# A change to a kernel

A Trainium2 kernel in Tile for eight cores. Each change is traced through the code before it is run; then its result is given, and at the end why.

## The inputs

From the reference program:

~~~python
kernel_name = 'mk_flamingo_gated_d1_seqx_r8_1554b9'
~~~

The reference program's inputs, by name, type and shape, before any split over the cores:

~~~text
x: bfloat16 [64, 64, 256]
ctx_2048: bfloat16 [64, 64, 256]
g_xattn: bfloat16 [1]
g_ffn: bfloat16 [1]
L0_ffn_w_router: bfloat16 [256, 16]
L0_ffn_w_gate: bfloat16 [16, 256, 128]
L0_ffn_w_up: bfloat16 [16, 256, 128]
L0_ffn_w_down: bfloat16 [16, 128, 256]
L0_ffn_w_sh_gate: bfloat16 [256, 704]
L0_ffn_w_sh_up: bfloat16 [256, 704]
L0_ffn_w_sh_down: bfloat16 [704, 256]
L0_ffn_w_sh_expert_gate: bfloat16 [256, 1]
~~~

## The kernel

This version passes the check below. Lines that stand in the diff are not repeated here, as marked.

~~~python
import numpy as np
import ml_dtypes
from concourse import mybir
from concourse.libnrt import (
    PhysicalAddress,
    get_dma_mask_from_physical,
)
BF = mybir.dt.bfloat16
F32 = mybir.dt.float32
ACTF = mybir.ActivationFunctionType
ALU = mybir.AluOpType
AX = mybir.AxisListType
# ... lines 13 to 23 stand in the diff
    q = p % 64
    k = np.arange(64)
    c[:, 256:320] = np.where(k[None, :] > q[:, None], -200.0, 0.0)
# ... lines 27 to 33 stand in the diff
    out = outs[0][:, :, :]
# ... lines 35 to 47 stand in the diff
        cc = es.enter_context(
            tc.collective(
                replica_groups=[list(range(8))], shared_outs=[land[:]], sems=3
            )
# ... lines 52 to 72 stand in the diff
            in_=ins["L0_ffn_w_router"].rearrange("(p k) e -> p k e", k=2),
        )
        nc.sync.dma_start(
            out=wr[:, :, 16:17],
            in_=ins["L0_ffn_w_sh_expert_gate"].rearrange("(p k) e -> p k e", k=2),
        )
        wg = cp.tile([128, 16, 2, 128], BF, name="wg")
        wu = cp.tile([128, 16, 2, 128], BF, name="wu")
        wd = cp.tile([128, 16, 256], BF, name="wd")
        wsg = cp.tile([128, 2, 768], BF, name="wsg")
        wsu = cp.tile([128, 2, 768], BF, name="wsu")
        wsd = cp.tile([128, 6, 256], BF, name="wsd")
        gv = ins["L0_ffn_w_gate"].rearrange("e (p k) f -> p e k f", k=2)
        uv = ins["L0_ffn_w_up"].rearrange("e (p k) f -> p e k f", k=2)
        dv = ins["L0_ffn_w_down"].rearrange("e f h -> f e h")
        wsdv = ins["L0_ffn_w_sh_down"]
        for c in range(4):
            s = slice(4 * c, 4 * c + 4)
            nc.sync.dma_start(out=wg[:, s], in_=gv[:, s])
            nc.sync.dma_start(out=wu[:, s], in_=uv[:, s])
        nc.sync.dma_start(
            out=wsg[:, :, 0:704],
            in_=ins["L0_ffn_w_sh_gate"].rearrange("(p k) f -> p k f", k=2),
        )
        nc.sync.dma_start(
            out=wsu[:, :, 0:704],
            in_=ins["L0_ffn_w_sh_up"].rearrange("(p k) f -> p k f", k=2),
        )
        for c in range(2):
            s = slice(8 * c, 8 * c + 8)
            nc.sync.dma_start(out=wd[:, s], in_=dv[:, s])
        nc.sync.dma_start(
# ... lines 105 to 114 stand in the diff
        nc.scalar.activation(warm[:], mhalf[:], ACTF.Exp)
        vd = cp.tile([128, 8, 8, 2, 17], BF, name="vd")
        nc.gpsimd.memset(vd[:], 0.0)
        for d in range(2):
            ps = slice(64 * d, 64 * d + 64)
            nc.gpsimd.memset(vd[ps, :, :, d, 16:17], 1.0)
        nc.vector.memset(wsg[:, :, 704:768], 0.0)
        nc.vector.memset(wsu[:, :, 704:768], 0.0)
        nc.vector.memset(wsd[64:128, 5, :], 0.0)
        hm32 = cp.tile([128, 4], F32, name="hm32")
# ... lines 125 to 371 stand in the diff
        for ep in range(8):
            groups.append([(wg[:, e], wu[:, e], wd[:, e, :], e) for e in (2 * ep, 2 * ep + 1)])
        for sp in range(3):
            grp = []
            for s in (2 * sp, 2 * sp + 1):
                fs = slice(128 * s, 128 * s + 128)
# ... lines 378 to 429 stand in the diff
                rank = arm.logical % 8
                base = arm.logical - rank
                if rank != 0:
                    ph = logical_to_phys(base, arm.node_id_4)
                    pa = PhysicalAddress.from_phys(ph, node_id=arm.node_id_4)
                    cc.remote_dma(
                        land[:, rank, ts, :],
                        ob[:, ts, :],
                        remote_sem=cc.sems[idx],
                        pid=pa.pnc,
                        routing_id=pa.rid,
                        dma_engine_mask=get_dma_mask_from_physical(arm.pa.phys, ph),
                    )
                else:
                    if idx == 0:
                        cc.wait_entry_barrier(synchronizes=[land[:]])
                    total = 0
                    for r in range(1, 8):
                        ps = logical_to_phys(base + r, arm.node_id_4)
                        total += bin(
                            get_dma_mask_from_physical(ps, arm.pa.phys)
                        ).count("1")
                    nc.sync.dma_start(out=outv[:, 0, ts, :], in_=ob[:, ts, :])
                    cc.wait_inc(cc.sems[idx], total, acquire=[land[:, :, ts, :]])
                    if n == 1:
                        nc.sync.dma_start(
                            out=outv[:, 1:8, t0, :], in_=land[:, 1:8, t0, :]
                        )
                    else:
                        for t in range(t0, t0 + n):
# ... lines 460 to 512 stand in the diff
    from concourse.libnrt import logical_to_physical_core_id
    return logical_to_physical_core_id(lg, node, trn_type="TRN2")
~~~

## The check

Each version is built for the chip and then run in the instruction-level simulator with its race detector on. The run must end, and the outputs must be finite and agree with the reference within bounds. A version can fail by a data race, a semaphore race, a deadlock, NaN or inf, wrong values, a read of memory that it has not written, or a refusal by the build. The simulator fills memory that was never written with NaN and refuses most reads of bytes that still belong to an earlier tile. Tile gives a tile its slot at its first write; tiles of one tag take their slots in the order in which the code first writes them, while other ready work may be reordered; a deadlock over slots is found when the kernel is built. The race detector takes semaphore waits and drains, with what follows from them, as order. Queue order serves between TensorE's matmuls and transposes, except in the row-tile case below; on another engine it does not order a compute instruction's write after an earlier compute instruction's read, whatever the distance. It also counts as data races, when nothing orders them, two engines on one PSUM bank and 32-partition quadrant, reads included; two matmuls from different row tiles of one tiling mode into one bank and quadrant; and two Pool instructions in which different Q7 cores both read or both write the same 16 partitions, the cores being counted from each operand's start partition. A wait on an engine's compute instruction covers its earlier compute instructions. Most reads of SBUF or PSUM bytes last written under another tensor's name are refused, padding included.

## Change 1, to the kernel above

~~~diff
--- before.py
+++ after.py
@@ -13,11 +13,34 @@
 ENG = mybir.EngineType
 NT = 4
 NH = 2
+ORDER = """
+tm0 bn0 bn1 kt0 sm0 ag0 ag1 kT0@a bn3 sm1 eps0 km0@v kt1 pw1_0 kt3 kT1@a kT3@a bn2 kt2
+ap1_0 km3@g kT2@a ag2 ag3 qt0 ap1_1 eps1 qT0@a km1@v qt1 ss0 qT1@a tt0 mxa0 ss1 pw1_1
+tgx mxb0 V3 ap1_3 nt0 tgf mxa1 sm3 V0 nm0@a qt3 ts0 mxb1 qT3@a V1 ss3 ex0 ap1_2 km2@g
+nt1 qt2 mxa3 tm1 nm1@a tt1 qT2@a mxb3 ts1 av0 ex1 sm2 rc0 nt3 V2 ss2 mu0 nm3@a tm3 mxa2
+ad0@g av1 tt3 rc1 ts3 b2_0 tm2 mu1 ex3 tt2 mxb2 ad1@g g2_0 nt2 e2_0 b2_1 av3 pw0 nm2@a
+g2_1 rc3 ts2 e2_1 l2_0 pw1 ex2 mu3 ht0 l2_1 ad3@g hc0@v ht1 av2 hc1@v b2_3 lo0 gu0_8 rc2
+g2_3 lc0@v mu2 e2_3 ad2@g gu0_0 si0_8 pw3 b2_2 a1_0_8 gu0_6 si0_0 g2_2 l2_3 e2_2 a1_0_0
+lo1 gu0_4 pw2 si0_6 lc1@a l2_2 R0_5 R0_1 gu0_7 a1_0_6 si0_4 R0_2 R0_3 a1_0_4 R0_6@g ht2
+R0_4 gu0_9 si0_7 R0_8 hc2@v R0_7 a1_0_7 lo2 ht3 si0_9 gu0_10 R0_9 hc3@v lc2@a R0_10
+a1_0_9 lo3 gu1_2 R0_11 si0_10 R0_16 lc3@v R0_12 R1_1 R1_5 R0_13 R1_3 a1_0_10 R0_14@g
+R1_4 gu1_8 si1_2 R1_8 R1_2 R1_16 R0_15 R1_6@g a1_1_2 gu1_9 si1_8 R0_17 R1_9 R1_7 R1_10
+a1_1_8 gu1_1 si1_9 R1_11 R1_12 a1_1_9 cp0 gu1_5 si1_1 R1_13 R1_14@g ct0@a a1_1_1 gu1_3
+si1_5 R1_15 R1_17 a1_1_5 gu1_6 si1_3 a1_1_3 gu1_10 si1_6 a1_1_6 gu0_5 si1_10 a1_1_10
+gu0_1 si0_5 a2_0_0@g a1_0_5 gu0_2 si0_1 a2_0_4@g a1_0_1 gu1_7 si0_2 a2_0_1@g a1_0_2 cp1
+accB0 gu0_3 si1_7 a2_0_6@v a2_0_7@g a2_0_5@v a1_1_7 gu1_0 si0_3 ct1@v a2_0_2@g a2_0_10@v
+a2_0_9@v accA dn0_1 si1_0 a1_0_3 dn0_4 a1_1_0 a2_0_3@g dn0_6 a2_0_8@v dn0_0 dn0_9 dn0_5
+dn0_7 dn0_10 dn0_8 a2_1_1@v a2_1_0@g dn0_2 dn1_0_1 dn0_3 a2_1_3@v a2_1_2@g dn1_0_0 finA
+dn1_0_3 gu1_4 a2_1_7@v a2_1_9@g a2_1_6@v a2_1_10@v dn1_0_7 si1_4 dn1_0_6 a2_1_8@v
+a2_1_5@g dn1_0_2 dn1_0_9 a1_1_4 dn1_0_10 dn1_0_8 a2_1_4@g accB1 dn1_1_1 dn1_1_8 dn1_0_5
+dn1_1_5 dn1_1_7 dn1_0_4 dn1_1_4 finB0 dn1_1_3 dn1_1_10 dn1_1_9 dn1_1_2 dn1_1_6 dn1_1_0
+finB1
+"""
 def input_shard_spec():
     b = ("core_a", "core_b", "hbm")
     return {"x": (b, None, None), "ctx_2048": (b, None, None)}
 def _consts():
-    c = np.zeros((128, 340), np.float32)
+    c = np.zeros((128, 404), np.float32)
     c[:, 0:128] = np.eye(128)
     c[:, 128:256] = 200.0 * np.eye(128)
     p = np.arange(128)
@@ -27,7 +50,13 @@
     for j in range(4):
         c[:, 320 + j] = ((p % 64) // 16 == j).astype(np.float32)
     c[:, 324:340] = np.arange(16)[None, :]
+    c[:, 340:404] = np.where(q[:, None] > k[None, :], -200.0, 0.0)
     return c.astype(ml_dtypes.bfloat16)
+def _selectors():
+    c = np.zeros((128, 8, 64), np.float32)
+    for r in range(2):
+        c[64 * r + np.arange(8), np.arange(8), :] = 1.0
+    return c.reshape(128, 512).astype(ml_dtypes.bfloat16)
 def kernel(tc, ins, outs):
     nc = tc.nc
     ins = {k: v[tuple(slice(None) for _ in v.shape)] for k, v in ins.items()}
@@ -35,13 +64,14 @@
     x = ins["x"].flatten_outer_dims()
     ctx = ins["ctx_2048"].flatten_outer_dims()
     consts = nc.inline_tensor(_consts(), name="attn_consts")
+    selectors = nc.inline_tensor(_selectors(), name="attn_selectors")
     from contextlib import ExitStack
     with ExitStack() as es:
         cp = es.enter_context(tc.sbuf_pool(name="const", bufs=1))
-        wp = es.enter_context(tc.sbuf_pool(name="work", bufs=3))
-        ap_ = es.enter_context(tc.sbuf_pool(name="act", bufs=4))
-        a1p = es.enter_context(tc.sbuf_pool(name="act1", bufs=12))
-        a2p = es.enter_context(tc.sbuf_pool(name="act2", bufs=14))
+        wp = es.enter_context(tc.sbuf_pool(name="work", bufs=4))
+        ap_ = es.enter_context(tc.sbuf_pool(name="act", bufs=6))
+        a1p = es.enter_context(tc.sbuf_pool(name="act1", bufs=22))
+        a2p = es.enter_context(tc.sbuf_pool(name="act2", bufs=22))
         ps_sc = es.enter_context(tc.psum_pool(name="ps_sc", bufs=3))
         ps_w = es.enter_context(tc.psum_pool(name="ps_w", bufs=2))
         land = cp.tile([128, 8, NT, 256], BF, name="land")
@@ -52,21 +82,24 @@
         )
         xt = cp.tile([128, NT, 256], BF, name="xt")
         kt_in = cp.tile([128, NT, 256], BF, name="kt_in")
-        cst = cp.tile([128, 340], BF, name="cst")
+        cst = cp.tile([128, 404], BF, name="cst")
         xv = x.rearrange("(t p) d -> p t d", p=128)
         cv = ctx.rearrange("(t p) d -> p t d", p=128)
+        nc.scalar.dma_start(out=cst[:], in_=consts[:, :])
         nc.sync.dma_start(out=xt[:, 0:2, :], in_=xv[:, 0:2, :])
-        nc.scalar.dma_start(out=cst[:], in_=consts[:, :])
         nc.sync.dma_start(out=kt_in[:, 0:2, :], in_=cv[:, 0:2, :])
         nc.sync.dma_start(out=xt[:, 2:4, :], in_=xv[:, 2:4, :])
         nc.sync.dma_start(out=kt_in[:, 2:4, :], in_=cv[:, 2:4, :])
         vraw = cp.tile([128, 8, 256], BF, name="vraw")
         cb_v = ctx.rearrange("(b k) d -> k b d", k=64)
         for d in range(2):
-            nc.scalar.dma_start(out=vraw[64 * d : 64 * d + 64, :, :], in_=cb_v)
+            nc.sync.dma_start(out=vraw[64 * d : 64 * d + 64, :, :], in_=cb_v)
+        sel = cp.tile([128, 8, 64], BF, name="sel")
+        nc.scalar.dma_start(out=sel[:].rearrange("p a k -> p (a k)"), in_=selectors[:, :])
         gx = cp.tile([128, 1], BF, name="gx")
         gf = cp.tile([128, 1], BF, name="gf")
         nc.sync.dma_start(out=gx[:], in_=ins["g_xattn"].unsqueeze(0).to_broadcast([128, 1]))
+        nc.sync.dma_start(out=gf[:], in_=ins["g_ffn"].unsqueeze(0).to_broadcast([128, 1]))
         wr = cp.tile([128, 2, 17], BF, name="wr")
         nc.sync.dma_start(
             out=wr[:, :, 0:16],
@@ -105,10 +138,12 @@
             out=wsd[:, 0:5, :], in_=wsdv[0:640, :].rearrange("(t p) h -> p t h", p=128)
         )
         nc.sync.dma_start(out=wsd[0:64, 5, :], in_=wsdv[640:704, :])
-        nc.sync.dma_start(out=gf[:], in_=ins["g_ffn"].unsqueeze(0).to_broadcast([128, 1]))
         ident = cst[:, 0:128]
         ident200 = cst[:, 128:256]
         maskneg = cst[:, 256:320]
+        masknegT = cst[:, 340:404]
+        zz = cp.tile([128, 512], BF, name="zz")
+        nc.vector.memset(zz[:], 0.0)
         mhalf = cp.tile([128, 2], F32, name="mhalf")
         nc.vector.memset(mhalf[:], -0.5)
         warm = cp.tile([128, 2], F32, name="warm")
@@ -125,247 +160,370 @@
         nc.vector.tensor_copy(hm32[:], cst[:, 320:324])
         iota = cp.tile([128, 16], F32, name="iota")
         nc.gpsimd.tensor_copy(iota[:], cst[:, 324:340])
-        def build_v(b2):
-            bs = slice(2 * b2, 2 * b2 + 2)
-            for d in range(2):
-                ps = slice(64 * d, 64 * d + 64)
-                nc.gpsimd.tensor_copy(
-                    vd[ps, bs, :, d, 0:16],
-                    vraw[ps, bs, :].rearrange("p b (m d e) -> p b m d e", d=2, e=16)[
-                        :, :, :, d, :
-                    ],
-                )
         tgx = cp.tile([128, 1], F32, name="tgx")
         tgf = cp.tile([128, 1], F32, name="tgf")
         x1 = cp.tile([128, NT, 256], F32, name="x1")
         hT = cp.tile([128, NH, 2, 256], BF, name="hT")
         lg = cp.tile([128, NT, 17], F32, name="lg")
-        def moments(src, mv, var):
-            st = wp.tile([128, 6], F32, name="st")
-            nc.vector.bn_stats(st[:], src)
-            nc.vector.bn_aggr(mv, st[:])
-            nc.vector.tensor_scalar(var, mv[:, 1:2], 1e-5, None, ALU.add)
-        st_ = [dict() for _ in range(NT)]
-        def ln1(t0):
-            mv = wp.tile([128, 2, 2], F32, name="mva")
-            rs = wp.tile([128, 2], F32, name="rsa")
-            for i in range(2):
-                moments(xt[:, t0 + i, :], mv[:, i], rs[:, i : i + 1])
-            nc.gpsimd.tensor_tensor(rs[:], rs[:], mhalf[:], ALU.pow)
-            for i in range(2):
-                hn = wp.tile([128, 256], BF, name="hn")
-                nc.gpsimd.tensor_scalar(
-                    hn[:],
-                    xt[:, t0 + i, :],
+        nmxs = [cp.tile([128, 2, 64], BF, name=f"nmx{t}") for t in range(NT)]
+        for t in range(NT):
+            (nc.vector if t < 2 else nc.gpsimd).memset(nmxs[t][:], 0.0)
+        cb = [cp.tile([128, 17, 256], BF, name=f"cb{h}") for h in range(NH)]
+        V, P, A = nc.vector, nc.gpsimd, nc.scalar
+        step = {}
+        T = {}
+        def on(*names):
+            def reg(f):
+                for n in names:
+                    step[n] = f
+                return f
+            return reg
+        def copy(eng, dst, src):
+            if eng is A:
+                A.copy(dst, src)
+            else:
+                eng.tensor_copy(dst, src)
+        def attention(t):
+            h, i = t // 2, t % 2
+            qsl = [slice(0, 64), slice(64, 128)]
+            @on(f"bn{t}")
+            def _(e):
+                if i == 0 or ("st", h) not in T:
+                    T["st", h] = wp.tile([128, 2, 6], F32, name="sta")
+                    T["mv", h] = wp.tile([128, 2, 2], F32, name="mva")
+                    T["rs", h] = wp.tile([128, 2], F32, name="rsa")
+                V.bn_stats(T["st", h][:, i], xt[:, t, :])
+            @on(f"ag{t}")
+            def _(e):
+                V.bn_aggr(T["mv", h][:, i], T["st", h][:, i])
+            if i == 1:
+                @on(f"eps{h}")
+                def _(e):
+                    V.tensor_scalar(T["rs", h][:], T["mv", h][:, :, 1], 1e-5, None, ALU.add)
+                @on(f"pw1_{h}")
+                def _(e):
+                    P.tensor_tensor(T["rs", h][:], T["rs", h][:], mhalf[:], ALU.pow)
+            @on(f"kt{t}")
+            def _(e):
+                T["kps", t] = ps_w.tile([128, 2, 128], BF, name="kps", tag="w")
+                for g in range(2):
+                    nc.tensor.transpose(
+                        T["kps", t][:, g, :], kt_in[:, t, 128 * g : 128 * g + 128], ident
+                    )
+            @on(f"kT{t}")
+            def _(e):
+                T["kT", t] = wp.tile([128, 2, 128], BF, name="kT")
+                copy(e, T["kT", t][:], T["kps", t][:])
+            @on(f"km{t}")
+            def _(e):
+                kT = T["kT", t]
+                km = T["km", t] = wp.tile([128, 4, 2, 128], BF, name="km")
+                if e is V:
+                    for j in range(4):
+                        V.tensor_scalar(km[:, j], kT[:], hm32[:, j : j + 1], None, ALU.mult)
+                else:
+                    e.tensor_tensor(
+                        km[:].rearrange("p j g k -> p j (g k)"),
+                        kT[:]
+                        .rearrange("p g k -> p (g k)")
+                        .unsqueeze(1)
+                        .to_broadcast([128, 4, 256]),
+                        cst[:, 320:324].unsqueeze(2).to_broadcast([128, 4, 256]),
+                        ALU.mult,
+                    )
+            @on(f"ap1_{t}")
+            def _(e):
+                mv, rs = T["mv", h], T["rs", h]
+                T["hn", t] = wp.tile([128, 256], BF, name="hn")
+                V.tensor_scalar(
+                    T["hn", t][:],
+                    xt[:, t, :],
                     mv[:, i, 0:1],
                     rs[:, i : i + 1],
                     ALU.subtract,
                     ALU.mult,
                 )
-                st_[t0 + i].update(hn=hn)
-        def s0k(t):
-            kps = ps_w.tile([128, 2, 128], BF, name="kps", tag="w")
-            for g in range(2):
-                nc.tensor.transpose(
-                    kps[:, g, :], kt_in[:, t, 128 * g : 128 * g + 128], ident
-                )
-            kT = wp.tile([128, 2, 128], BF, name="kT")
-            nc.scalar.copy(kT[:], kps[:])
-            km = wp.tile([128, 4, 2, 128], BF, name="km")
-            for j in range(4):
-                nc.vector.tensor_scalar(
-                    km[:, j], kT[:], hm32[:, j : j + 1], None, ALU.mult
-                )
-            st_[t].update(km=km)
-        def s0q(t):
-            hn = st_[t]["hn"]
-            qps = ps_w.tile([128, 2, 128], BF, name="qps", tag="w")
-            for g in range(2):
-                nc.tensor.transpose(
-                    qps[:, g, :], hn[:, 128 * g : 128 * g + 128], ident
-                )
-            qT = wp.tile([128, 2, 128], BF, name="qT")
-            nc.scalar.copy(qT[:], qps[:])
-            st_[t].update(qT=qT)
-        def s1(t):
-            km, qT = st_[t]["km"], st_[t]["qT"]
-            sc = ps_sc.tile([128, 2, 2, 4, 64], F32, name="sc", tag="sc")
-            for r in range(2):
-                nc.tensor.matmul(
-                    sc[:, r].rearrange("p a b k -> p (a b) k"),
-                    ident200,
-                    maskneg.unsqueeze(1).to_broadcast([128, 8, 64]),
-                    start=True,
-                    stop=True,
-                )
-            for b in range(2):
-                qs = slice(64 * b, 64 * b + 64)
+            @on(f"qt{t}")
+            def _(e):
+                T["qps", t] = ps_w.tile([128, 2, 128], BF, name="qps", tag="w")
                 for g in range(2):
+                    nc.tensor.transpose(
+                        T["qps", t][:, g, :], T["hn", t][:, 128 * g : 128 * g + 128], ident
+                    )
+            @on(f"qT{t}")
+            def _(e):
+                T["qT", t] = wp.tile([128, 2, 128], BF, name="qT")
+                copy(e, T["qT", t][:], T["qps", t][:])
+            def mask(dst, m):
+                for c in qsl:
                     for r in range(2):
-                        rs_ = slice(64 * r, 64 * r + 64)
                         nc.tensor.matmul(
-                            sc[qs, r, g],
-                            qT[rs_, g, qs],
-                            km[rs_, :, g, qs],
-                            start=False,
+                            dst[c, r],
+                            ident200[qsl[r], qsl[r]],
+                            m[qsl[r]].unsqueeze(1).to_broadcast([64, 8, 64]),
+                            start=True,
                             stop=True,
                             skip_group_check=True,
                         )
-            nmx = wp.tile([128, 16], BF, name="nmx")
-            nc.vector.tensor_reduce(
-                nmx[:],
-                sc[:].rearrange("p r a b k -> p (r a b) k"),
-                AX.X,
-                ALU.max,
-                negate=True,
-            )
-            nps = ps_w.tile([16, 128], BF, name="nps", tag="w")
-            nc.tensor.transpose(nps[:], nmx[:], ident)
-            nmT = wp.tile([16, 128], BF, name="nmT")
-            nc.vector.tensor_copy(nmT[:], nps[:])
-            for r in range(2):
-                nc.tensor.matmul(
-                    sc[:, r].rearrange("p a b k -> p (a b) k"),
-                    nmT[:],
-                    cst[0:16, 8 * r : 8 * r + 8].unsqueeze(2).to_broadcast([16, 8, 64]),
-                    start=False,
-                    stop=True,
-                    skip_group_check=True,
-                )
-            pe = wp.tile([128, 2, 2, 2, 128], BF, name="pe")
-            nc.scalar.activation(
-                pe[:].rearrange("p r a b k -> p (r a b k)"),
-                sc[:].rearrange("p r a b k -> p (r a b k)"),
-                ACTF.Exp,
-                scale=0.25,
-            )
-            st_[t].update(pe=pe)
-        def s2(t):
-            pe = st_[t]["pe"]
-            pps = ps_w.tile([128, 8, 128], BF, name="pps", tag="w")
-            for g in range(2):
+            @on(f"sm{t}")
+            def _(e):
+                T["sc", t] = ps_sc.tile([128, 2, 2, 4, 64], F32, name="sc", tag="sc")
+                mask(T["sc", t][:].rearrange("p r a b k -> p r (a b) k"), maskneg)
+            @on(f"ss{t}")
+            def _(e):
+                km, qT, sc = T["km", t], T["qT", t], T["sc", t]
+                for g in range(2):
+                    for b in range(2):
+                        for r in range(2):
+                            nc.tensor.matmul(
+                                sc[qsl[b], r, g],
+                                qT[qsl[r], g, qsl[b]],
+                                km[qsl[r], :, g, qsl[b]],
+                                start=False,
+                                stop=True,
+                                skip_group_check=True,
+                            )
+            def row_max(r):
+                V.tensor_reduce(
+                    nmxs[t][:, r, 0:8],
+                    T["sc", t][:, r].rearrange("p a b k -> p (a b) k"),
+                    AX.X,
+                    ALU.max,
+                    negate=True,
+                )
+            on(f"mxa{t}")(lambda e: row_max(0))
+            on(f"mxb{t}")(lambda e: row_max(1))
+            @on(f"nt{t}")
+            def _(e):
+                T["nps", t] = ps_w.tile([128, 128], BF, name="nps", tag="w")
+                nc.tensor.transpose(
+                    T["nps", t][:], nmxs[t][:].rearrange("p r a -> p (r a)"), ident
+                )
+            @on(f"nm{t}")
+            def _(e):
+                T["nmT", t] = wp.tile([128, 128], BF, name="nmT")
+                copy(e, T["nmT", t][:], T["nps", t][:])
+            @on(f"tm{t}")
+            def _(e):
+                T["sct", t] = ps_sc.tile([128, 2, 2, 2, 2, 64], F32, name="sct", tag="sc")
+                mask(T["sct", t][:].rearrange("p r g j b q -> p r (g j b) q"), masknegT)
+            @on(f"tt{t}")
+            def _(e):
+                km, qT, sct = T["km", t], T["qT", t], T["sct", t]
+                for g in range(2):
+                    for b in range(2):
+                        for jp in range(2):
+                            for d in range(2):
+                                for r in range(2):
+                                    nc.tensor.matmul(
+                                        sct[qsl[d], r, g, jp, b],
+                                        km[qsl[r], 2 * jp + d, g, qsl[b]],
+                                        qT[qsl[r], g, qsl[b]],
+                                        start=False,
+                                        stop=True,
+                                        skip_group_check=True,
+                                    )
+            @on(f"ts{t}")
+            def _(e):
+                nmT, sct = T["nmT", t], T["sct", t]
+                for g in range(2):
+                    for jp in range(2):
+                        for d in range(2):
+                            for r in range(2):
+                                nc.tensor.matmul(
+                                    sct[qsl[d], r, g, jp].rearrange("p b q -> p (b q)"),
+                                    sel[qsl[r], 4 * g + 2 * jp + d, :],
+                                    nmT[qsl[r], :],
+                                    start=False,
+                                    stop=True,
+                                    skip_group_check=True,
+                                )
+            @on(f"ex{t}")
+            def _(e):
+                T["pT", t] = wp.tile([128, 2, 2, 2, 128], BF, name="pT")
+                A.activation(
+                    T["pT", t][:].rearrange("p r g j q -> p (r g j q)"),
+                    T["sct", t][:].rearrange("p r g j b q -> p (r g j b q)"),
+                    ACTF.Exp,
+                    scale=0.25,
+                )
+            @on(f"V{t}")
+            def _(e):
+                bs = slice(2 * t, 2 * t + 2)
+                for d in range(2):
+                    P.tensor_copy(
+                        vd[qsl[d], bs, :, d, 0:16],
+                        vraw[qsl[d], bs, :].rearrange(
+                            "p b (m d e) -> p b m d e", d=2, e=16
+                        )[:, :, :, d, :],
+                    )
+            @on(f"av{t}")
+            def _(e):
+                pT = T["pT", t]
+                av = T["av", t] = ps_w.tile([128, 16, 17], F32, name="av", tag="w")
                 for r in range(2):
-                    for jp in range(2):
-                        nc.tensor.transpose(
-                            pps[:, 4 * g + 2 * r + jp, :], pe[:, r, g, jp, :], ident
-                        )
-            pT = wp.tile([128, 8, 128], BF, name="pT")
-            nc.scalar.copy(pT[:], pps[:])
-            av = ps_w.tile([128, 16, 17], F32, name="av", tag="w")
-            for m in range(8):
-                for b in range(2):
-                    qs = slice(64 * b, 64 * b + 64)
+                    for g in range(2):
+                        for jp in range(2):
+                            m = 4 * g + 2 * r + jp
+                            for b in range(2):
+                                nc.tensor.matmul(
+                                    av[qsl[b], 2 * m : 2 * m + 2, :].rearrange(
+                                        "p a e -> p (a e)"
+                                    ),
+                                    pT[:, r, g, jp, qsl[b]],
+                                    vd[:, 2 * t + b, m].rearrange("p a e -> p (a e)"),
+                                    start=True,
+                                    stop=True,
+                                )
+            @on(f"rc{t}")
+            def _(e):
+                T["rsum", t] = wp.tile([128, 16], F32, name="rsum")
+                V.reciprocal(T["rsum", t][:], T["av", t][:, :, 16])
+            @on(f"mu{t}")
+            def _(e):
+                V.scalar_tensor_tensor(
+                    x1[:, t].rearrange("p (h e) -> p h e", e=16),
+                    T["av", t][:, :, 0:16],
+                    tgx[:, 0:1],
+                    T["rsum", t][:].unsqueeze(2).to_broadcast([128, 16, 16]),
+                    ALU.mult,
+                    ALU.mult,
+                )
+            @on(f"ad{t}")
+            def _(e):
+                e.tensor_tensor(x1[:, t], x1[:, t], xt[:, t], ALU.add)
+            @on(f"b2_{t}")
+            def _(e):
+                T["st2", t] = wp.tile([128, 6], F32, name="stb")
+                V.bn_stats(T["st2", t][:], x1[:, t])
+            @on(f"g2_{t}")
+            def _(e):
+                T["mv2", t] = wp.tile([128, 2], F32, name="mvb")
+                V.bn_aggr(T["mv2", t][:], T["st2", t][:])
+            @on(f"e2_{t}")
+            def _(e):
+                T["rs2", t] = wp.tile([128, 1], F32, name="rsb")
+                V.tensor_scalar(T["rs2", t][:], T["mv2", t][:, 1:2], 1e-5, None, ALU.add)
+            @on(f"pw{t}")
+            def _(e):
+                P.tensor_tensor(T["rs2", t][:], T["rs2", t][:], mhalf[:, 0:1], ALU.pow)
+            @on(f"l2_{t}")
+            def _(e):
+                T["h2", t] = wp.tile([128, 256], BF, name="h2")
+                V.tensor_scalar(
+                    T["h2", t][:],
+                    x1[:, t],
+                    T["mv2", t][:, 0:1],
+                    T["rs2", t][:, 0:1],
+                    ALU.subtract,
+                    ALU.mult,
+                )
+            @on(f"ht{t}")
+            def _(e):
+                T["hps", t] = ps_w.tile([128, 2, 128], BF, name="hps", tag="w")
+                h2v = T["h2", t][:].rearrange("p (c k) -> p k c", k=2)
+                for k in range(2):
+                    nc.tensor.transpose(T["hps", t][:, k, :], h2v[:, k, :], ident)
+            tsl = slice(128 * i, 128 * i + 128)
+            @on(f"hc{t}")
+            def _(e):
+                copy(e, hT[:, h, :, tsl], T["hps", t][:])
+            @on(f"lo{t}")
+            def _(e):
+                T["lps", t] = ps_w.tile([128, 17], F32, name="lps", tag="w")
+                for k in range(2):
                     nc.tensor.matmul(
-                        av[qs, 2 * m : 2 * m + 2, :].rearrange("p a e -> p (a e)"),
-                        pT[:, m, qs],
-                        vd[:, 2 * t + b, m].rearrange("p a e -> p (a e)"),
-                        start=True,
-                        stop=True,
+                        T["lps", t][:],
+                        hT[:, h, k, tsl],
+                        wr[:, k, :],
+                        start=(k == 0),
+                        stop=(k == 1),
                     )
-            st_[t].update(av=av)
-        def s3(t):
-            av = st_[t]["av"]
-            rsum = wp.tile([128, 16], F32, name="rsum")
-            nc.vector.reciprocal(rsum[:], av[:, :, 16])
-            nc.vector.scalar_tensor_tensor(
-                x1[:, t].rearrange("p (h e) -> p h e", e=16),
-                av[:, :, 0:16],
-                tgx[:, 0:1],
-                rsum[:].unsqueeze(2).to_broadcast([128, 16, 16]),
-                ALU.mult,
-                ALU.mult,
-            )
-            nc.vector.tensor_tensor(x1[:, t], x1[:, t], xt[:, t], ALU.add)
-            h2 = wp.tile([128, 256], BF, name="h2")
-            mv = wp.tile([128, 2], F32, name="mvb")
-            rs = wp.tile([128, 1], F32, name="rsb")
-            moments(x1[:, t], mv[:], rs[:])
-            nc.gpsimd.tensor_tensor(rs[:], rs[:], mhalf[:, 0:1], ALU.pow)
-            nc.vector.tensor_scalar(
-                h2[:], x1[:, t], mv[:, 0:1], rs[:, 0:1], ALU.subtract, ALU.mult
-            )
-            hps = ps_w.tile([128, 2, 128], BF, name="hps", tag="w")
-            h2v = h2[:].rearrange("p (c k) -> p k c", k=2)
-            for k in range(2):
-                nc.tensor.transpose(hps[:, k, :], h2v[:, k, :], ident)
-            nc.vector.tensor_copy(
-                hT[:, t // 2, :, 128 * (t % 2) : 128 * (t % 2) + 128], hps[:]
-            )
-            lps = ps_w.tile([128, 17], F32, name="lps", tag="w")
-            for k in range(2):
-                nc.tensor.matmul(
-                    lps[:],
-                    hT[:, t // 2, k, 128 * (t % 2) : 128 * (t % 2) + 128],
-                    wr[:, k, :],
-                    start=(k == 0),
-                    stop=(k == 1),
-                )
-            nc.vector.tensor_copy(lg[:, t], lps[:])
-        cbs = {}
+            @on(f"lc{t}")
+            def _(e):
+                copy(e, lg[:, t], T["lps", t][:])
+        on("tgx")(lambda e: A.activation(tgx[:], gx[:], ACTF.Tanh))
+        on("tgf")(lambda e: A.activation(tgf[:], gf[:], ACTF.Tanh))
         def routing(h):
-            m8 = wp.tile([128, 2, 8], F32, name="m8")
-            i8 = wp.tile([128, 2, 8], mybir.dt.uint32, name="i8")
-            for i in range(2):
-                nc.vector.max(m8[:, i], lg[:, 2 * h + i, 0:16])
-                nc.vector.max_index(i8[:, i], m8[:, i], lg[:, 2 * h + i, 0:16])
-            w4 = wp.tile([128, 2, 4], F32, name="w4")
-            wn = wp.tile([128, 2, 4], F32, name="wn")
-            nc.vector.tensor_tensor(
-                w4[:], m8[:, :, 0:4], m8[:, :, 0:1].to_broadcast([128, 2, 4]), ALU.subtract
-            )
-            nc.scalar.activation(w4[:], w4[:], ACTF.Tanh, scale=0.5)
-            sg_ = wp.tile([128, 2, 1], F32, name="sg_")
-            nc.scalar.activation(
-                sg_[:], lg[:, 2 * h : 2 * h + 2, 16:17], ACTF.Tanh, scale=0.5
-            )
-            nc.vector.tensor_scalar(wn[:], w4[:], -1.0, 1.0, ALU.mult, ALU.add)
-            nc.vector.reciprocal(wn[:], wn[:])
-            nc.vector.scalar_tensor_tensor(w4[:], w4[:], 1.0, wn[:], ALU.add, ALU.mult)
-            s4 = wp.tile([128, 2], F32, name="s4")
-            nc.vector.tensor_reduce(s4[:], w4[:], AX.X, ALU.add)
-            nc.vector.reciprocal(s4[:], s4[:])
-            nc.vector.tensor_tensor(
-                w4[:], w4[:], s4[:].unsqueeze(2).to_broadcast([128, 2, 4]), ALU.mult
-            )
-            i4 = wp.tile([128, 2, 4], F32, name="i4")
-            nc.vector.tensor_copy(i4[:], i8[:, :, 0:4])
-            oh = wp.tile([128, 2, 4, 16], F32, name="oh")
-            for i in range(2):
-                nc.vector.tensor_tensor(
-                    oh[:, i],
-                    iota[:].unsqueeze(1).to_broadcast([128, 4, 16]),
-                    i4[:, i].unsqueeze(2).to_broadcast([128, 4, 16]),
+            m8 = cp.tile([128, 2, 8], F32, name=f"m8{h}")
+            i8 = cp.tile([128, 2, 8], mybir.dt.uint32, name=f"i8{h}")
+            i4 = cp.tile([128, 2, 4], F32, name=f"i4{h}")
+            w4 = cp.tile([128, 2, 4], F32, name=f"w4{h}")
+            wn = cp.tile([128, 2, 4], F32, name=f"wn{h}")
+            s4 = cp.tile([128, 2], F32, name=f"s4{h}")
+            sg_ = cp.tile([128, 2, 1], F32, name=f"sg{h}")
+            oh = cp.tile([128, 2, 4, 16], F32, name=f"oh{h}")
+            cmb = cp.tile([128, 2, 17], BF, name=f"cmb{h}")
+            cm = cp.tile([128, 2, 16], F32, name=f"cm{h}")
+            cT = cp.tile([17, 256], BF, name=f"cT{h}")
+            ls = slice(2 * h, 2 * h + 2)
+            def max8(e):
+                for i in range(2):
+                    V.max(m8[:, i], lg[:, 2 * h + i, 0:16])
+            def idx8(e):
+                for i in range(2):
+                    V.max_index(i8[:, i], m8[:, i], lg[:, 2 * h + i, 0:16])
+            steps = [
+                max8,
+                idx8,
+                lambda e: V.tensor_tensor(
+                    w4[:],
+                    m8[:, :, 0:4],
+                    m8[:, :, 0:1].to_broadcast([128, 2, 4]),
+                    ALU.subtract,
+                ),
+                lambda e: A.activation(w4[:], w4[:], ACTF.Tanh, scale=0.5),
+                lambda e: A.activation(sg_[:], lg[:, ls, 16:17], ACTF.Tanh, scale=0.5),
+                lambda e: e.tensor_copy(i4[:], i8[:, :, 0:4]),
+                lambda e: V.tensor_tensor(
+                    oh[:],
+                    iota[:].unsqueeze(1).unsqueeze(1).to_broadcast([128, 2, 4, 16]),
+                    i4[:].unsqueeze(3).to_broadcast([128, 2, 4, 16]),
                     ALU.is_equal,
-                )
-                nc.vector.tensor_tensor(
-                    oh[:, i],
-                    oh[:, i],
-                    w4[:, i].unsqueeze(2).to_broadcast([128, 4, 16]),
+                ),
+                lambda e: V.tensor_scalar(wn[:], w4[:], -1.0, 1.0, ALU.mult, ALU.add),
+                lambda e: V.reciprocal(wn[:], wn[:]),
+                lambda e: V.scalar_tensor_tensor(
+                    w4[:], w4[:], 1.0, wn[:], ALU.add, ALU.mult
+                ),
+                lambda e: V.tensor_reduce(s4[:], w4[:], AX.X, ALU.add),
+                lambda e: V.reciprocal(s4[:], s4[:]),
+                lambda e: V.tensor_tensor(
+                    w4[:], w4[:], s4[:].unsqueeze(2).to_broadcast([128, 2, 4]), ALU.mult
+                ),
+                lambda e: e.tensor_tensor(
+                    oh[:],
+                    oh[:],
+                    w4[:].unsqueeze(3).to_broadcast([128, 2, 4, 16]),
                     ALU.mult,
-                )
-            cm = wp.tile([128, 2, 17], F32, name="cm")
-            nc.vector.tensor_reduce(
-                cm[:, :, 0:16], oh[:].rearrange("p i f e -> p i e f"), AX.X, ALU.add
-            )
-            nc.vector.tensor_scalar(
-                cm[:, :, 16:17], sg_[:], 0.5, 0.5, ALU.mult, ALU.add
-            )
-            cmb = wp.tile([128, 2, 17], BF, name="cmb")
-            nc.vector.tensor_copy(cmb[:], cm[:])
-            cps = ps_w.tile([17, 2, 128], BF, name="cps", tag="w")
-            for i in range(2):
-                nc.tensor.transpose(cps[:, i, :], cmb[:, i, :], ident)
-            cT = wp.tile([17, 256], BF, name="cT")
-            nc.vector.tensor_copy(cT[:], cps[:].rearrange("p i q -> p (i q)"))
-            cd = nc.dram_tensor(f"comb_dram{h}", [17, 256], BF)
-            nc.sync.dma_start(out=cd[:, :], in_=cT[:])
-            cb = cp.tile([128, 17, 256], BF, name=f"cb{h}")
-            for e0, e1 in ((0, 4), (4, 10), (10, 17)):
-                nc.sync.dma_start(
-                    out=cb[:, e0:e1].rearrange("p e q -> p (e q)"),
-                    in_=cd[e0:e1, :].rearrange("e q -> (e q)").partition_broadcast(128),
-                )
-            cbs[h] = cb
+                ),
+                lambda e: V.tensor_reduce(
+                    cm[:], oh[:].rearrange("p i f e -> p i e f"), AX.X, ALU.add
+                ),
+                lambda e: V.tensor_scalar(
+                    cmb[:, :, 16:17], sg_[:], 0.5, 0.5, ALU.mult, ALU.add
+                ),
+                lambda e: V.tensor_copy(cmb[:, :, 0:16], cm[:]),
+            ]
+            for n, f in enumerate(steps):
+                on(f"R{h}_{n + 1}")(f)
+            @on(f"cp{h}")
+            def _(e):
+                T["cps", h] = ps_w.tile([17, 2, 128], BF, name="cps", tag="w")
+                for i in range(2):
+                    nc.tensor.transpose(T["cps", h][:, i, :], cmb[:, i, :], ident)
+            @on(f"ct{h}")
+            def _(e):
+                copy(e, cT[:], T["cps", h][:].rearrange("p i q -> p (i q)"))
+                cd = nc.dram_tensor(f"comb_dram{h}", [17, 256], BF)
+                nc.sync.dma_start(out=cd[:, :], in_=cT[:])
+                for e0, e1 in ((0, 4), (4, 10), (10, 17)):
+                    nc.sync.dma_start(
+                        out=cb[h][:, e0:e1].rearrange("p e q -> p (e q)"),
+                        in_=cd[e0:e1, :]
+                        .rearrange("e q -> (e q)")
+                        .partition_broadcast(128),
+                    )
         ob = cp.tile([128, NT, 256], BF, name="ob")
         outv = out.flatten_outer_dims().rearrange("(r t p) d -> p r t d", r=8, p=128)
         groups = []
@@ -378,52 +536,82 @@
                 grp.append((wsg[:, :, fs], wsu[:, :, fs], wsd[:, s, :], 16))
             groups.append(grp)
         NG = len(groups)
-        def gate_up(h, grp):
-            gu = ps_sc.tile([128, 2, 2, 256], F32, name="gu", tag="sc")
-            for w in range(2):
+        def ffn(h, gi):
+            grp = groups[gi]
+            @on(f"gu{h}_{gi}")
+            def _(e):
+                gu = T["gu", h, gi] = ps_sc.tile([128, 2, 2, 256], F32, name="gu", tag="sc")
+                for w in range(2):
+                    for i in range(2):
+                        for k in range(2):
+                            nc.tensor.matmul(
+                                gu[:, w, i],
+                                grp[i][w][:, k, :],
+                                hT[:, h, k, :],
+                                start=(k == 0),
+                                stop=(k == 1),
+                            )
+            @on(f"si{h}_{gi}")
+            def _(e):
+                T["sg", h, gi] = ap_.tile([128, 2, 256], BF, name="sg")
+                A.activation(T["sg", h, gi][:], T["gu", h, gi][:, 0], ACTF.Silu)
+            @on(f"a1_{h}_{gi}")
+            def _(e):
+                T["a1", h, gi] = a1p.tile([128, 2, 256], BF, name="a1")
+                V.tensor_tensor(
+                    T["a1", h, gi][:], T["gu", h, gi][:, 1], T["sg", h, gi][:], ALU.mult
+                )
+            @on(f"a2_{h}_{gi}")
+            def _(e):
+                T["a2", h, gi] = a2p.tile([128, 2, 256], BF, name="a2")
+                e0 = grp[0][3]
+                if e0 == 16:
+                    c_ = cb[h][:, 16:17, :].to_broadcast([128, 2, 256])
+                else:
+                    c_ = cb[h][:, e0 : e0 + 2, :]
+                e.tensor_tensor(T["a2", h, gi][:], T["a1", h, gi][:], c_, ALU.mult)
+            def down(acc, qs):
+                left[acc] -= 1
                 for i in range(2):
-                    for k in range(2):
+                    for n, q in enumerate(qs):
                         nc.tensor.matmul(
-                            gu[:, w, i],
-                            grp[i][w][:, k, :],
-                            hT[:, h, k, :],
-                            start=(k == 0),
-                            stop=(k == 1),
+                            T[acc][:, n, :],
+                            T["a2", h, gi][:, i, 128 * q : 128 * q + 128],
+                            grp[i][2],
+                            start=(left[acc] == NG - 1 and i == 0 and n == 0),
+                            stop=(left[acc] == 0 and i == 1),
+                            skip_group_check=True,
                         )
-            sg = ap_.tile([128, 2, 256], BF, name="sg")
-            a1 = a1p.tile([128, 2, 256], BF, name="a1")
-            nc.scalar.activation(sg[:], gu[:, 0], ACTF.Silu)
-            nc.vector.tensor_tensor(a1[:], gu[:, 1], sg[:], ALU.mult)
-            return a1
-        def combine(h, grp, a1, eng):
-            a2 = a2p.tile([128, 2, 256], BF, name="a2")
-            e0 = grp[0][3]
-            if e0 == 16:
-                c_ = cbs[h][:, 16:17, :].to_broadcast([128, 2, 256])
+            if h == 0:
+                on(f"dn0_{gi}")(lambda e: down("accA", (0, 1)))
             else:
-                c_ = cbs[h][:, e0 : e0 + 2, :]
-            eng.tensor_tensor(a2[:], a1[:], c_, ALU.mult)
-            return a2
-        def down(acc, h, grp, a2, qs, first, last):
-            for i in range(2):
-                for q in qs:
-                    nc.tensor.matmul(
-                        acc[:, 2 * h + q, :],
-                        a2[:, i, 128 * q : 128 * q + 128],
-                        grp[i][2],
-                        start=(first and i == 0 and q == qs[0]),
-                        stop=(last and i == 1),
-                        skip_group_check=True,
-                    )
-        def finish_tiles(acc, t0, n):
-            nc.vector.scalar_tensor_tensor(
-                ob[:, t0 : t0 + n, :],
-                acc[:, t0 : t0 + n, :],
-                tgf[:, 0:1],
-                x1[:, t0 : t0 + n, :],
-                ALU.mult,
-                ALU.add,
-            )
+                on(f"dn1_0_{gi}")(lambda e: down("accB0", (0,)))
+                on(f"dn1_1_{gi}")(lambda e: down("accB1", (1,)))
+        left = {}
+        def accumulator(acc, t0, n):
+            left[acc] = NG
+            @on(acc)
+            def _(e):
+                T[acc] = ps_w.tile([128, n, 256], F32, name=acc, tag="w")
+            @on("fin" + acc[3:])
+            def _(e):
+                V.scalar_tensor_tensor(
+                    ob[:, t0 : t0 + n, :],
+                    T[acc][:],
+                    tgf[:, 0:1],
+                    x1[:, t0 : t0 + n, :],
+                    ALU.mult,
+                    ALU.add,
+                )
+        for t in range(NT):
+            attention(t)
+        for h in range(NH):
+            routing(h)
+            for gi in range(NG):
+                ffn(h, gi)
+        accumulator("accA", 0, 2)
+        accumulator("accB0", 2, 1)
+        accumulator("accB1", 3, 1)
         def send(idx, t0, n):
             ts = slice(t0, t0 + n)
             for arm in tc.SwitchCoreId([ENG.Pool, ENG.SP]):
@@ -460,53 +648,17 @@
                             nc.sync.dma_start(
                                 out=outv[:, 1:8, t, :], in_=land[:, 1:8, t, :]
                             )
-        s0k(0)
-        s0k(1)
-        ln1(0)
-        s0q(0)
-        s0q(1)
-        s1(0)
-        s1(1)
-        nc.scalar.activation(tgx[:], gx[:], ACTF.Tanh)
-        s0k(2)
-        s0k(3)
-        build_v(0)
-        ln1(2)
-        s0q(2)
-        s0q(3)
-        build_v(1)
-        s2(0)
-        s2(1)
-        s1(2)
-        s3(0)
-        s3(1)
-        s1(3)
-        build_v(2)
-        build_v(3)
-        nc.scalar.activation(tgf[:], gf[:], ACTF.Tanh)
-        routing(0)
-        s2(2)
-        s2(3)
-        s3(2)
-        s3(3)
-        routing(1)
-        acc = ps_sc.tile([128, NT, 256], F32, name="acc", tag="sc")
-        for gi, grp in enumerate(groups):
-            a1 = gate_up(0, grp)
-            a2 = combine(0, grp, a1, nc.gpsimd)
-            down(acc, 0, grp, a2, (0, 1), gi == 0, gi == NG - 1)
-        finish_tiles(acc, 0, 2)
+        engines = {"a": A, "v": V, "g": P}
+        with tc.manual_schedule(
+            engines={ENG.PE, ENG.Activation, ENG.DVE, ENG.Pool}
+        ):
+            dm = ps_w.tile([128, 512], F32, name="dm", tag="w")
+            for _ in range(6):
+                nc.tensor.matmul(dm[:], zz[:, 0:128], zz[:], start=True, stop=True)
+            for word in ORDER.split():
+                name, _, eng = word.partition("@")
+                step[name](engines.get(eng))
         send(0, 0, 2)
-        a2s = []
-        for gi, grp in enumerate(groups):
-            a1 = gate_up(1, grp)
-            a2 = combine(1, grp, a1, nc.vector if gi % 3 == 1 else nc.gpsimd)
-            down(acc, 1, grp, a2, (0,), gi == 0, gi == NG - 1)
-            a2s.append(a2)
-        finish_tiles(acc, 2, 1)
-        for gi, grp in enumerate(groups):
-            down(acc, 1, grp, a2s[gi], (1,), False, gi == NG - 1)
-        finish_tiles(acc, 3, 1)
         send(1, 2, 1)
         send(2, 3, 1)
 def logical_to_phys(lg, node):
~~~

### Trace

1. The hunks in order.
 - ORDER: a word list that fixes the issue order.
 - `_consts` grows from 340 to 404 columns, adding a transposed mask. `_selectors` adds a [128, 512] inline tensor.
 - Pools: work 3→4, act 4→6, act1 12→22, act2 14→22; ps_sc 3 and ps_w 2 stay.
 - Loads: `cst` goes first, `vraw` moves to sync, `sel` is new, `gf` moves up.
 - New tiles: `zz`, `nmx0..3` and `cb0/1`. The old helpers become closures in `step`, sharing tiles through dict `T`.
 - Attention scores are computed twice: `sc` for the row maximum, and `sct`, transposed, for the exponent.
 - FFN accumulators become accA, accB0 and accB1 in ps_w.
 - The body becomes a `manual_schedule` loop over ORDER, followed by three sends.

2. PSUM size. `sc`, `sct` and `gu` are 1024 fp32 = 4 KiB, two banks each; three slots make 6 banks. In ps_w the largest tiles are `dm` and accA at 2 KiB, and two slots make 2 banks. The total is 8, which fits exactly.

3. Do different row tiles meet in one bank? `mask` writes `dst[c, r]` from `ident200[qsl[r], qsl[r]]`. Row half r goes to index r, and one r spans 512 fp32 = one bank. In `ss` the output is `sc[qsl[b], r, g]` with operands at `qsl[r]`; `tt` and `ts` write `sct[qsl[d], r, ...]` from `qsl[r]`. Row tile 0 stays in the first bank and row tile 1 in the second. The index r closes it. The `start=True` mask covers all 512 columns of its own 64 partitions before the accumulating matmuls, so the bits are set, as the Trainium skill's PSUM page describes (clearing goes by bank and written quadrants).

4. Is the transposed arithmetic right? The score column in `sc` is a = 4g + j. `nmxs[t][:, r, 0:8]` transposes to row 64r + a of `nmT`. `sel[qsl[r], 4*g+2*jp+d, :]` is one only at row 64r + 4g + 2jp + d, so the matching maximum is added over all 64 keys, for columns (b q). `masknegT` has -200 where the partition's key exceeds the free query, the transpose of `maskneg`. In `av`, m = 4g + 2r + jp and the head 2m + d equals 8g + 4r + 2jp + d, which is how feature 128g + 64r + 16j numbers heads. Columns 8:64 of each `nmx` are memset to zero before the transpose reads them. The values hold.

5. ps_sc slots, in first-write order: tm0, sm0, sm1, then sm3. `sc` of tile 0 is last read by `mxb0`, and ORDER has `mxb0 V3 ap1_3 nt0 tgf mxa1 sm3`, so the release precedes. Then tm1 follows `mxb1` and `ex0`; sm2 follows `ex1`; tm3 follows `mxb3`. tm2 follows `ex1`, while sm2 and tm3 hold the other two. Later, `gu0_6` comes third after `gu0_8` and `gu0_0`, and `gu0_4` follows `a1_0_8`. No cycle.

6. ps_w slots: dm, kt0, kt1 (dm has no reader), kt3 after `kT0`, kt2 after `kT1`, qt0 after `kT3`, qt1 after `kT2`, nt0 after `qT0`, qt3 after `qT1`. In the middle, av2 needs the slot of hps0, and `hc0@v ht1 av2` gives it. At the end, cp1 and accB0 precede accA, which follows `ct1@v`; `finA` precedes `accB1`. Each release stands earlier in the list. No deadlock shows.

7. Now the LayerNorm tiles shared by two token tiles. `bn{t}` does:
 `if i == 0 or ("st", h) not in T:` followed by three new tiles, then `V.bn_stats(T["st", h][:, i], xt[:, t, :])`.
 Does each half get written into the tile that is read? For h = 0 the list has `bn0 bn1 ... ag0 ag1`. bn0 has i = 0 and allocates; bn1 has i = 1, finds the key and writes [:, 1] of the same tile. Both halves are written.

8. For h = 1 the list has `kT0@a bn3 sm1 eps0 km0@v kt1 pw1_0 kt3 kT1@a kT3@a bn2 kt2 ap1_0 km3@g kT2@a ag2 ag3`. So bn3 comes first: t = 3, h = 1, i = 1, and `("st", 1) not in T` is true. It allocates the second `sta` and writes its [:, 1]. Then bn2: t = 2, h = 1, i = 0. The first operand of the `or` is true whatever T holds, so it allocates a third `sta` and rebinds `T["st", 1]`, then writes only [:, 0].

9. Next ag2 reads [:, 0] of the third tile, which is written. ag3 is `V.bn_aggr(T["mv", h][:, i], T["st", h][:, i])` with i = 1, so it reads [:, 1] of the third tile. Does anything else write it? The only writer of `T["st", 1][:, 1]` is bn3, which runs once and wrote the second tile. bn1 wrote h = 0's. So six fp32 per partition are read with no writer.

10. Could a reused slot hide this? `wp` has bufs=4 and `sta` is allocated three times (bn0, bn3, bn2), so the third allocation has a slot no earlier `sta` needed to give up, and bn3's result sits in a different slot. Even with reuse, bytes of an earlier tile would be refused. The result is an unwritten read in either case. The replaced `mva` and `rsa` are harmless: ag2, ag3 and eps1 write the new ones after bn2.

11. Where it would spread: eps1 → pw1_1 → ap1_3 → qt3 and the scores of tile 3. The simulator's fill there is NaN, so a NaN result is the same event seen one step later. The fault is fixed by program text and does not depend on timing.

12. Remaining places. The routing steps read `lg` after lc1 (R0_5 first) and after lc3 (R1_1 first). Each `down` counter runs 11 → 0, and accB1's list names all eleven groups. `finB1` ends the list, and the sends follow. Pool is given SBUF operands only (`km3@g`, `ad0@g`, `a2_*@g`). None of these fails earlier than ag3.

13. Weighing: slots, banks and the transposed algebra hold on the printed lines. The certain fault is ag3 reading half of a statistics tile that bn2 re-created after bn3 had filled the older one. It comes early in the vector queue on every schedule. The forecast is a refused or NaN read of never-written memory; the direct description is the unwritten read, with the NaN label as the nearest alternative.

Verdict before the run: it reads memory that it has not written, or goes out of bounds (chance of passing: 3 in 100).

### Result

The version read memory that it had not written, or went out of bounds.

~~~text
concourse.bass_interp.WorkerFailure: Worker process crashed during simulation: 1 (exit code 1), 2 (exit code 1), 3 (exit code 1), 4 (exit code 1), 5 (exit code 1), 6 (exit code 1), 7 (exit code 1), 8 (exit code 1)
Worker 1 raised RuntimeError: Attempt to read data for sbuf tensor sta_271 (id: 69) accessed memory that's uninitialized
(The other workers' errors are in this exception's `raised`, and on stderr.)
~~~

## Trying a fix

Steps 8 and 9 found this fault. Tensor `sta_271` fits the `sta` tile that `bn2` re-creates after `bn3`, whose second half `ag3` reads unwritten, on all 8 workers. Allocation must depend only on the missing key; the condition serves either order, without reordering ORDER.

~~~diff
--- before.py
+++ after.py
@@ -189,5 +189,5 @@
             @on(f"bn{t}")
             def _(e):
-                if i == 0 or ("st", h) not in T:
+                if ("st", h) not in T:
                     T["st", h] = wp.tile([128, 2, 6], F32, name="sta")
                     T["mv", h] = wp.tile([128, 2, 2], F32, name="mva")
~~~

Now `bn3` allocates the three tiles for h = 1 and `bn2` reuses them, so `ag2` and `ag3` read written halves; h = 0 is unchanged. One fewer allocation of each tag adds no space or slot wait. The early crash could have hidden a later race, especially between Pool instructions or in PSUM, but the printed release orders and banks hold, so passing is likely. Chance of passing: 88 in 100.

The patched version passed the check.

The run confirms that one shared allocation for `bn3` and `bn2` closes the fault; the patched version was not run on a chip. The patch cures it and gives up no overlap and no part of the change. "on all 8 workers" goes too far: the message shows the error of worker 1 alone, and exit code 1 for the others. "must depend only on the missing key" is too strong: `bn2` before `bn3` in ORDER would also do.

## Why change 1 failed

The deciding rule comes from the check and the code: bytes must be written before they are read, in the tile that the name is bound to at the read. Before the change, `ln1` made `mva` and `rsa` once for both tiles, and each `moments` call made its own `st`, filled it and aggregated it at once, so no order of words could part the two. A chip would be harmed as well, by the code itself: `ag3` would take leftover SBUF bytes as statistics and wrong mean and variance would normalize tile 3 (not run).

The trace in hindsight. Two slips are harmless. Step 1 counts `cb0/1` as new, though the old `routing` already made `cb{h}` in the same pool. Step 6 sets `accB0` before `accA` among the ps_w slots, but those two words only call `tile()`, and a slot is given at the first write. `dn0_1` writes accA before `dn1_0_1` writes accB0, so accA takes its slot first, and `ct0@a` and `ct1@v` have freed both slots by then.

Steps 8 and 9 decided the outcome and hold. Step 10 closed the escape by slot reuse. The result settles the doubt of step 13 between an unwritten read and NaN, since the simulator refused the read itself.

The failing run did not test all of the bank finding of step 3, nor the transposed-score finding of step 4. The patched version passed with those lines untouched, which bears out their conclusions that no bank race or wrong value follows, and no second fault showed behind the first.

To carry over. When a change moves fixed program order into a reorderable list, run each lazy "create on first use" condition in the listed order. A test on the index as well as on the key can replace a tile that its partner has already half filled.
